# A change to a kernel

A Trainium2 kernel in Tile for eight cores. Each change is traced through the code before it is run; then its result is given, and at the end why.

## The inputs

From the reference program:

~~~python
kernel_name = 'mk_seq_preln_d1_jaxref_r8_8ba3ef'
~~~

The reference program's inputs, by name, type and shape, before any split over the cores:

~~~text
L0_attn_x: bfloat16 [4, 1024, 128]
L0_attn_Wq: bfloat16 [128, 128]
L0_attn_bq: bfloat16 [128]
L0_attn_Wk: bfloat16 [128, 128]
L0_attn_bk: bfloat16 [128]
L0_attn_Wv: bfloat16 [128, 128]
L0_attn_bv: bfloat16 [128]
L0_attn_Wo: bfloat16 [128, 128]
L0_attn_bo: bfloat16 [128]
L0_ffn_Wg: bfloat16 [128, 8]
L0_ffn_Ws1: bfloat16 [128, 256]
L0_ffn_Ws3: bfloat16 [128, 256]
L0_ffn_Ws2: bfloat16 [256, 128]
L0_ffn_We1: bfloat16 [8, 128, 256]
L0_ffn_We3: bfloat16 [8, 128, 256]
L0_ffn_We2: bfloat16 [8, 256, 128]
~~~

## The kernel

This version passes the check below.

~~~python
from contextlib import ExitStack
import ml_dtypes
import numpy as np
from concourse import bass, mybir
BF = mybir.dt.bfloat16
FH = mybir.dt.float16
F32 = mybir.dt.float32
ACT = mybir.ActivationFunctionType
ALU = mybir.AluOpType
ENG = mybir.EngineType
EPS = 1e-5
H, NS = 16, 4
MASKED = -60000.0
SCALE = 1.0 / float(np.sqrt(8.0))
def input_shard_spec():
    return {"L0_attn_x": (("core_a", "core_b"), None, None)}
def kernel(tc, ins, outs):
    nc = tc.nc
    out = outs[0]
    x = ins["L0_attn_x"]
    pid = nc.partition_id()
    par = nc.snap(pid & 1)
    k = np.arange(128)[:, None]
    i = np.arange(64)[None, :]
    masks = np.stack([np.where(k <= 2 * i + p, 0.0, MASKED) for p in range(2)], 0).astype(np.float16)
    mask_d = nc.inline_tensor(masks, name="causal_masks")
    hm = np.zeros((128, H, 128), np.float16)
    for h in range(H):
        hm[8 * h : 8 * h + 8, h, :] = 1.0
    hm_d = nc.inline_tensor(hm, name="head_masks")
    eyes = np.stack([np.eye(128, dtype=ml_dtypes.bfloat16).view(np.float16), np.eye(128, dtype=np.float16)], 1)
    id_d = nc.inline_tensor(eyes, name="idents_bf_fh")
    sel = np.zeros((8, 8, 128), np.float16)
    for e in range(8):
        sel[e, e, :] = 1.0
    sel_d = nc.inline_tensor(sel, name="expert_sel")
    with ExitStack() as st:
        cp = st.enter_context(tc.sbuf_pool(name="const", bufs=1))
        wk = st.enter_context(tc.sbuf_pool(name="work", bufs=2))
        pp = st.enter_context(tc.sbuf_pool(name="probs", bufs=8))
        sm = st.enter_context(tc.sbuf_pool(name="small", bufs=4))
        ff = st.enter_context(tc.sbuf_pool(name="ffn", bufs=4))
        psS = st.enter_context(tc.psum_pool(name="psS", bufs=2))
        psA = st.enter_context(tc.psum_pool(name="psA", bufs=1))
        psH = st.enter_context(tc.psum_pool(name="psH", bufs=2))
        x_sb = cp.tile([128, 8, 128], BF, name="x_sb")
        xv = x[0].rearrange("(s p) d -> p s d", p=128)
        idents = cp.tile([128, 2, 128], FH, name="idents")
        ident, idh = idents[:, 0, :].bitcast(BF), idents[:, 1, :]
        wraw = cp.tile([128, 4, 128], BF, name="wraw")
        bqk = cp.tile([128, 2], BF, name="bqk")
        hmask = cp.tile([128, H, 128], FH, name="hmask")
        bvo = cp.tile([128, 2, 128], BF, name="bvo")
        cmask = cp.tile([128, 64], FH, name="cmask")
        xq = cp.tile([128, NS, 128], BF, name="xq")
        wg = cp.tile([128, 8], BF, name="wg")
        esel = cp.tile([8, 8, 128], FH, name="esel")
        w1 = cp.tile([128, 9, 256], BF, name="w1")
        w3 = cp.tile([128, 9, 256], BF, name="w3")
        w2 = cp.tile([128, 9, 2, 128], BF, name="w2")
        def attn_in(nm):
            return ins["L0_attn_" + nm]
        def ffn_in(nm):
            return ins["L0_ffn_" + nm]
        nc.sync.dma_start(out=x_sb[:, 0:2, :], in_=xv[:, 0:2, :])
        nc.scalar.dma_start(out=idents[:], in_=id_d[:, :, :])
        nc.sync.dma_start(out=wraw[:, 0, :], in_=attn_in("Wq")[:, :])
        nc.scalar.dma_start(out=wraw[:, 1, :], in_=attn_in("Wk")[:, :])
        nc.sync.dma_start(out=hmask[:, 0:8, :], in_=hm_d[:, 0:8, :])
        nc.gpsimd.dma_start(out=bqk[:, 0:1], in_=attn_in("bq")[:, None])
        nc.gpsimd.dma_start(out=bqk[:, 1:2], in_=attn_in("bk")[:, None])
        nc.gpsimd.dma_start(out=cmask[:], in_=mask_d[bass.ds(par, 1), :, :].rearrange("o k i -> (o k) i"))
        nc.sync.dma_start(out=x_sb[:, 2:4, :], in_=xv[:, 2:4, :])
        nc.sync.dma_start(out=wraw[:, 2, :], in_=attn_in("Wv")[:, :])
        nc.sync.dma_start(out=bvo[:, 0, :], in_=attn_in("bv")[None, :].to_broadcast([128, 128]))
        nc.sync.dma_start(out=hmask[:, 8:16, :], in_=hm_d[:, 8:16, :])
        nc.sync.dma_start(out=x_sb[:, 4:8, :], in_=xv[:, 4:8, :])
        nc.sync.dma_start(out=wraw[:, 3, :], in_=attn_in("Wo")[:, :])
        nc.sync.dma_start(out=bvo[:, 1, :], in_=attn_in("bo")[None, :].to_broadcast([128, 128]))
        nc.gpsimd.dma_start(
            out=xq[:], in_=x[0].rearrange("(j p t) d -> p j t d", p=128, t=2)[:, :, bass.ds(par, 1), :].rearrange("p j t d -> p j (t d)")
        )
        nc.sync.dma_start(out=wg[:], in_=ffn_in("Wg")[:, :])
        nc.sync.dma_start(out=esel[:], in_=sel_d[:, :, :])
        nc.sync.dma_start(out=w1[:, 8, :], in_=ffn_in("Ws1")[:, :])
        nc.sync.dma_start(out=w3[:, 8, :], in_=ffn_in("Ws3")[:, :])
        nc.sync.dma_start(out=w2[:, 8], in_=ffn_in("Ws2").rearrange("(c f) d -> f c d", f=128))
        nc.sync.dma_start(out=w1[:, 0:8, :], in_=ffn_in("We1").rearrange("e d f -> d e f"))
        nc.sync.dma_start(out=w3[:, 0:8, :], in_=ffn_in("We3").rearrange("e d f -> d e f"))
        for c in range(2):
            nc.sync.dma_start(out=w2[:, 0:8, c, :], in_=ffn_in("We2").rearrange("e (c f) d -> c f e d", f=128)[c])
        nhalf = cp.tile([128, 8], F32, name="nhalf")
        vaug = cp.tile([128, 8, H, 9], BF, name="vaug")
        bqkf = cp.tile([128, 2], F32, name="bqkf")
        idf = cp.tile([128, 128], F32, name="idf")
        wT = cp.tile([128, 3, 128], BF, name="wT")
        woT = cp.tile([128, 128], F32, name="woT")
        epst = cp.tile([128, 1], F32, name="epst")
        xn = cp.tile([128, 8, 128], FH, name="xn")
        xT = cp.tile([128, 8, 128], FH, name="xT")
        kT = cp.tile([128, 8, 128], FH, name="kT")
        qm = [cp.tile([128, H, 128], FH, name=f"qm{j}") for j in range(NS)]
        mv = cp.tile([128, 8, 2], F32, name="mv")
        rstd = cp.tile([128, 8], F32, name="rstd")
        xb = cp.tile([128, NS, 128], F32, name="xb")
        osb = [cp.tile([128, 128], BF, name=f"osb{j}") for j in range(NS)]
        every = [cp.tile([128, 8, 128], BF, name=f"every{j}") for j in range(NS)]
        xTq = xT[:].rearrange("p s t -> p (s t)").rearrange("p (j i t) -> p j i t", j=NS, t=2)
        sched = tc.manual_schedule(engines={ENG.PE, ENG.Activation, ENG.DVE, ENG.Pool})
        st.enter_context(sched)
        qs = {}
        def bn(src, mvt):
            stt = sm.tile([128, 6], F32, name="bnst")
            nc.vector.bn_stats(stt[:], src)
            nc.vector.bn_aggr(mvt, stt[:])
        def p_stats(j):
            stt = sm.tile([128, 2, 6], F32, name="bnst2")
            for n in range(2):
                nc.vector.bn_stats(stt[:, n, :], x_sb[:, 2 * j + n, :])
            for n in range(2):
                nc.vector.bn_aggr(mv[:, 2 * j + n, :], stt[:, n, :])
        def p_rstd_pool(j):
            sl = slice(2 * j, 2 * j + 2)
            ve = sm.tile([128, 2], F32, name="ve")
            nc.vector.tensor_scalar_add(ve[:], mv[:, sl, 1], EPS)
            nc.gpsimd.tensor_tensor(rstd[:, sl], ve[:], nhalf[:, 0:2], ALU.pow)
        def p_xn(j, eng):
            for s in (2 * j, 2 * j + 1):
                eng.tensor_scalar(xn[:, s, :], x_sb[:, s, :], mv[:, s, 0:1], rstd[:, s : s + 1], ALU.subtract, ALU.mult)
        def p_xT(j):
            sl = slice(2 * j, 2 * j + 2)
            pt = psH.tile([128, 2, 128], FH, tag="hg", name="pt")
            for s in (2 * j, 2 * j + 1):
                nc.tensor.transpose(pt[:, s - 2 * j, :], xn[:, s, :], idh)
            nc.vector.tensor_copy(xT[:, sl, :], pt[:])
        def p_qk(j):
            sl = slice(2 * j, 2 * j + 2)
            pk = psH.tile([128, 512], F32, tag="hg", name="pk")
            nc.tensor.matmul(pk[:, 0:128], wT[:, 0, :], xTq[:, j, :, bass.ds(par, 1)], start=True, stop=True)
            nc.tensor.matmul(pk[:, 256:512], wT[:, 1, :], xT[:, sl, :], start=True, stop=True)
            q = wk.tile([128, 128], FH, name="q")
            qs[j] = q
            nc.vector.tensor_scalar_add(q[:], pk[:, 0:128], bqkf[:, 0:1])
            kp = pk[:, 256:512].rearrange("p (s t) -> p s t", s=2)
            if j == 0:
                nc.scalar.activation(kT[:, sl, :], kp, ACT.Identity, bias=bqkf[:, 1:2])
            else:
                nc.vector.tensor_scalar_add(kT[:, sl, :], kp, bqkf[:, 1:2])
        def p_qm(j, eng, h0, n):
            eng.tensor_tensor(qm[j][:, h0 : h0 + n, :], qs[j][:].unsqueeze(1).to_broadcast([128, n, 128]), hmask[:, h0 : h0 + n, :], ALU.mult)
        def p_v(j):
            pv_ = psH.tile([128, 2, 128], F32, tag="hg", name="pvp")
            for s in (2 * j, 2 * j + 1):
                nc.tensor.matmul(pv_[:, s - 2 * j, :], xT[:, s, :], wT[:, 2, :], start=True, stop=True)
            for s in (2 * j, 2 * j + 1):
                nc.vector.tensor_tensor(
                    vaug[:, s, :, 0:8],
                    pv_[:, s - 2 * j, :].rearrange("p (h d) -> p h d", h=H),
                    bvo[:, 0, :].rearrange("p (h d) -> p h d", h=H),
                    ALU.add,
                )
        units = []
        for j in range(NS):
            order = [2 * j, 2 * j + 1] + list(range(2 * j))
            for kb in order:
                if kb == 2 * j + 1:
                    units.append((j, kb, list(range(16)), 64))
                else:
                    units.append((j, kb, list(range(8)), 0))
                    units.append((j, kb, list(range(8, 16)), 0))
        n_u = len(units)
        s_tiles, p_tiles, pv_t = {}, {}, {}
        last_of = {j: max(u for u in range(n_u) if units[u][0] == j) for j in range(NS)}
        pv_left = {j: sum(len(un[2]) for un in units if un[0] == j) for j in range(NS)}
        pv_first = {j: True for j in range(NS)}
        def e_qk(u):
            j, kb, heads, c0 = units[u]
            n = len(heads)
            s = psS.tile([128, 1024], F32, tag="S", name="S")
            s_tiles[u] = s
            for g in range(2):
                hs = heads[g * n // 2 : (g + 1) * n // 2]
                m = kb >= 2 * j
                nc.tensor.matmul(
                    s[:, 512 * g : 512 * (g + 1)], kT[:, kb, :], qm[j][:, hs[0] : hs[-1] + 1, c0:128], start=True, stop=not m
                )
                if m:
                    sv = s[:, 512 * g : 512 * (g + 1)].rearrange("p (h q) -> p h q", h=n // 2)[:, :, 0:64]
                    nc.tensor.matmul(sv, idh, cmask[:].unsqueeze(1).to_broadcast([128, n // 2, 64]), start=False, stop=True)
        def e_exp(u):
            j, kb, heads, c0 = units[u]
            n, w = len(heads), 128 - c0
            p = pp.tile([128, n, w], BF, tag="P", name="P")
            p_tiles[u] = p
            nc.scalar.activation(p[:], s_tiles.pop(u)[:].rearrange("p (h q) -> p h q", h=n), ACT.Exp, scale=SCALE)
        def e_pv(u):
            j, kb, heads, c0 = units[u]
            if j not in pv_t:
                pv_t[j] = psA.tile([128, H, 9], F32, tag="pv", name="pv")
            p = p_tiles.pop(u)
            for a, h in enumerate(heads):
                pv_left[j] -= 1
                nc.tensor.matmul(
                    pv_t[j][c0:128, h, :], p[:, a, :], vaug[:, kb, h, :], start=pv_first[j], stop=pv_left[j] == 0, skip_group_check=True
                )
                pv_first[j] = False
        x1s, x2Ts, ys = {}, {}, {}
        def g_post(j):
            pv = pv_t[j]
            rl = sm.tile([128, H], F32, name="rl")
            nc.vector.reciprocal(rl[:], pv[:, :, 8])
            a = wk.tile([128, H, 8], F32, name="a")
            nc.vector.tensor_tensor(a[:], pv[:, :, 0:8], rl[:].unsqueeze(2).to_broadcast([128, H, 8]), ALU.mult)
            yield
            pt = psH.tile([128, 128], F32, tag="hg", name="pat")
            nc.tensor.transpose(pt[:], a[:].rearrange("p h d -> p (h d)"), idf[:])
            aT = wk.tile([128, 128], F32, name="aT")
            nc.vector.tensor_copy(aT[:], pt[:])
            yield
            po = psH.tile([128, 128], F32, tag="hg", name="po")
            nc.tensor.matmul(po[:], aT[:], woT[:], start=True, stop=True)
            x1 = wk.tile([128, 128], F32, name="x1")
            x1s[j] = x1
            nc.vector.tensor_tensor(x1[:], po[:], xb[:, j, :], ALU.add)
            mv2 = sm.tile([128, 2], F32, name="mv2")
            bn(x1[:], mv2[:])
            ve = sm.tile([128, 1], F32, name="ve2")
            nc.vector.tensor_scalar_add(ve[:], mv2[:, 1:2], EPS)
            r2 = sm.tile([128, 1], F32, name="r2")
            nc.gpsimd.tensor_tensor(r2[:], ve[:], nhalf[:, 0:1], ALU.pow)
            yield
            xn2 = wk.tile([128, 128], FH, name="xn2")
            nc.vector.tensor_scalar(xn2[:], x1[:], mv2[:, 0:1], r2[:], ALU.subtract, ALU.mult)
            pt2 = psH.tile([128, 128], FH, tag="hg", name="pt2")
            nc.tensor.transpose(pt2[:], xn2[:], idh)
            x2T = wk.tile([128, 9, 128], FH, name="x2T")
            x2Ts[j] = x2T
            nc.vector.tensor_copy(x2T[:, 8, :], pt2[:])
            yield
        def e_gate(j):
            x2T = x2Ts[j]
            pg = psH.tile([128, 8], F32, tag="hg", name="pg")
            nc.tensor.matmul(pg[:], x2T[:, 8, :], wg[:], start=True, stop=True)
            th = sm.tile([128, 8], F32, name="th")
            nc.scalar.activation(th[:], pg[:], ACT.Tanh, scale=0.5)
            return th
        def e_topk(th):
            g = sm.tile([128, 8], F32, name="g")
            nc.vector.tensor_scalar(g[:], th[:], 0.5, 0.5, ALU.mult, ALU.add)
            m8 = sm.tile([128, 8], F32, name="m8")
            nc.vector.max(m8[:], g[:])
            den = sm.tile([128, 1], F32, name="den")
            nc.vector.memset(m8[:, 2:8], -1.0)
            nc.vector.tensor_tensor(den[:], m8[:, 0:1], m8[:, 1:2], ALU.add)
            rest = sm.tile([128, 8], F32, name="rest")
            nc.vector.match_replace(rest[:], m8[:], g[:], 0.0)
            rden = sm.tile([128, 1], F32, name="rden")
            nc.vector.reciprocal(rden[:], den[:])
            seln = sm.tile([128, 8], F32, name="seln")
            nc.vector.tensor_tensor(seln[:], g[:], rest[:], ALU.subtract)
            wgt = sm.tile([128, 8], FH, name="wgt")
            nc.vector.tensor_scalar(wgt[:], seln[:], rden[:], None, ALU.mult)
            return wgt
        def e_wgt(wgt):
            pwt = psH.tile([8, 128], FH, tag="hg", name="pwt")
            nc.tensor.transpose(pwt[:], wgt[:], idh)
            wgT = sm.tile([8, 128], FH, name="wgT")
            nc.vector.tensor_copy(wgT[:], pwt[:])
            return wgT
        def e_wx(j, wgT, c):
            x2T = x2Ts[j]
            pb = psH.tile([128, 4, 128], F32, tag="hg", name="pb")
            for e in range(4):
                nc.tensor.matmul(pb[:, e, :], esel[:, 4 * c + e, :], wgT[:], start=True, stop=True)
            nc.vector.tensor_tensor(x2T[:, 4 * c : 4 * c + 4, :], pb[:], x2T[:, 8, :].unsqueeze(1).to_broadcast([128, 4, 128]), ALU.mult)
        def g_route(j):
            wgt = e_topk(e_gate(j))
            yield
            wgT = e_wgt(wgt)
            yield
            for c in range(2):
                e_wx(j, wgT, c)
                yield
        pend_w2 = []
        def flush_w2(keep=0):
            while len(pend_w2) > keep:
                pend_w2.pop(0)()
        def mm_h(o, j, e):
            for f in range(2):
                nc.tensor.matmul(o[:, f, :], w1[:, e, 128 * f : 128 * f + 128], x2Ts[j][:, 8, :], start=True, stop=True)
        def mm_g(o, j, e):
            for f in range(2):
                nc.tensor.matmul(o[:, f, :], w3[:, e, 128 * f : 128 * f + 128], x2Ts[j][:, e, :], start=True, stop=True)
        def mm_y(j, b, e):
            for f in range(2):
                nc.tensor.matmul(ys[j][:], b[:, f, :], w2[:, e, f, :], start=(e == 8 and f == 0), stop=(e == 7 and f == 1))
        def g_ffn_unit(j, e):
            if e == 8:
                ys[j] = psA.tile([128, 128], F32, tag="y", name="y")
            hg = psH.tile([128, 2, 2, 128], F32, tag="hg", name="hg")
            mm_h(hg[:, 0], j, e)
            mm_g(hg[:, 1], j, e)
            t = ff.tile([128, 2, 128], BF, name="t")
            nc.scalar.activation(t[:], hg[:, 0], ACT.Tanh, scale=0.5)
            a = ff.tile([128, 2, 128], BF, name="fa")
            nc.vector.scalar_tensor_tensor(a[:], t[:], 1.0, hg[:, 0], ALU.add, ALU.mult)
            b = ff.tile([128, 2, 128], BF, name="fb")
            nc.vector.tensor_tensor(b[:], a[:], hg[:, 1], ALU.mult)
            flush_w2(1)
            pend_w2.append(lambda: mm_y(j, b, e))
            yield
        def e_out(j, k):
            nc.vector.scalar_tensor_tensor(osb[j][:], ys[j][:], k, x1s[j][:], ALU.mult, ALU.add)
        def g_ffn(j):
            for e in (8, 0, 1, 2, 3, 4, 5, 6, 7):
                yield from g_ffn_unit(j, e)
            flush_w2()
            e_out(j, 1.0 / 6.0)
        def last_slot(j):
            for _ in g_post(j):
                pass
            th = e_gate(j)
            ys[j] = psA.tile([128, 128], F32, tag="y", name="y")
            silu, prod = {}, {}
            def e_silu(es, h):
                silu[es] = ff.tile([128, len(es), 2, 128], BF, name="tsilu")
                nc.scalar.activation(silu[es][:], h, ACT.Silu)
            def e_prod(es, g):
                prod[es] = ff.tile([128, len(es), 2, 128], BF, name="tprod")
                nc.vector.tensor_tensor(prod[es][:], silu[es][:], g, ALU.mult)
            def e_y(es):
                for n, e in enumerate(es):
                    mm_y(j, prod[es][:, n], e)
            hg = psH.tile([128, 2, 1, 2, 128], F32, tag="hg", name="hg8")
            mm_h(hg[:, 0, 0], j, 8)
            mm_g(hg[:, 1, 0], j, 8)
            pairs = ((0, 1), (2, 3), (4, 5), (6, 7))
            h_t, g_t = {}, {}
            def e_h(es):
                if es[0] < 4:
                    s = psS.tile([128, 2, 2, 2, 128], F32, tag="S", name="S")
                    h_t[es], g_t[es] = s[:, 0], s[:, 1]
                else:
                    h_t[es] = psA.tile([128, 2, 2, 128], F32, tag="pv", name="h45")[:] if es[0] == 4 else psS.tile([128, 2, 2, 2, 128], F32, tag="S", name="S")[:, 0]
                for n, e in enumerate(es):
                    mm_h(h_t[es][:, n], j, e)
                e_silu(es, h_t[es])
            def e_g(es):
                if es not in g_t:
                    g_t[es] = psH.tile([128, 2, 2, 128], F32, tag="hg", name="g2")[:]
                for n, e in enumerate(es):
                    mm_g(g_t[es][:, n], j, e)
                e_prod(es, g_t[es])
            e_silu((8,), hg[:, 0])
            for es in pairs[:3]:
                e_h(es)
            wgt = e_topk(th)
            e_prod((8,), hg[:, 1])
            wgT = e_wgt(wgt)
            e_wx(j, wgT, 0)
            e_wx(j, wgT, 1)
            e_y((8,))
            for n, es in enumerate(pairs):
                e_g(es)
                if n == 0:
                    e_h(pairs[3])
                if n > 0:
                    e_y(pairs[n - 1])
            e_y(pairs[3])
            e_out(j, 1.0 / 3.0)
        ov = out.rearrange("b (j p t) d -> j p b t d", j=NS, t=2)
        def send(j):
            inc = cc.remote_dma_broadcast_einops(every[j][:], osb[j][:], remote_sem=cc.sems[j], repeat="R p f -> S p R f")
            cc.wait_inc(cc.sems[j], inc, acquire=[every[j][:]])
            nc.sync.dma_start(out=ov[j], in_=every[j][:].rearrange("p (b t) d -> p b t d", t=2))
        cc = st.enter_context(tc.collective(replica_groups=[list(range(8))], shared_outs=[e[:] for e in every], sems=NS))
        warm = cp.tile([128, 512], FH, name="warm")
        nc.vector.memset(warm[:], 0.0)
        nc.vector.memset(epst[:], EPS)
        nc.gpsimd.memset(nhalf[:], -0.5)
        nc.gpsimd.memset(vaug[:, :, :, 8:9], 1.0)
        nc.gpsimd.tensor_copy(idf[:], ident)
        wps = psA.tile([128, 512], F32, tag="y", name="wps")
        def warm_up(n):
            for _ in range(n):
                nc.tensor.matmul(wps[:], warm[:, 0:128], warm[:], start=True, stop=True)
        def p_wT(n):
            pw = psH.tile([128, 128], BF, tag="hg", name="pw")
            nc.tensor.transpose(pw[:], wraw[:, n, :], ident)
            nc.vector.tensor_copy(woT[:] if n == 3 else wT[:, n, :], pw[:])
        warm_up(3)
        p_stats(0)
        sd = sm.tile([128, 2], F32, name="sd")
        nc.scalar.activation(sd[:], mv[:, 0:2, 1], ACT.Sqrt, bias=epst[:])
        nc.vector.reciprocal(rstd[:, 0:2], sd[:])
        pw = psH.tile([128, 2, 128], BF, tag="hg", name="pwqk")
        for n in range(2):
            nc.tensor.transpose(pw[:, n, :], wraw[:, n, :], ident)
        warm_up(1)
        nc.scalar.copy(wT[:, 0:2, :], pw[:])
        nc.scalar.preload_act_table(ACT.Exp)
        p_xn(0, nc.vector)
        nc.vector.tensor_copy(bqkf[:], bqk[:])
        p_xT(0)
        p_stats(1)
        p_rstd_pool(1)
        p_qk(0)
        p_qm(0, nc.vector, 0, 4)
        p_qm(0, nc.vector, 4, 4)
        e_qk(0)
        p_qm(0, nc.vector, 8, 8)
        e_qk(1)
        p_xn(1, nc.vector)
        p_wT(2)
        p_xT(1)
        p_v(0)
        p_qk(1)
        p_qm(1, nc.vector, 0, 4)
        p_qm(1, nc.vector, 4, 4)
        def g_prologue():
            p_stats(2)
            p_rstd_pool(2)
            yield
            p_qm(1, nc.vector, 8, 8)
            p_wT(3)
            yield
            p_v(1)
            p_xn(2, nc.vector)
            nc.gpsimd.tensor_tensor(xb[:], xq[:], bvo[:, 1, :].unsqueeze(1).to_broadcast([128, NS, 128]), ALU.add)
            yield
            p_xT(2)
            p_stats(3)
            p_rstd_pool(3)
            yield
            p_qk(2)
            p_qm(2, nc.gpsimd, 0, 4)
            yield
            p_qm(2, nc.gpsimd, 4, 4)
            p_xn(3, nc.vector)
            p_v(2)
            yield
            p_qm(2, nc.gpsimd, 8, 4)
            p_xT(3)
            yield
            p_qm(2, nc.gpsimd, 12, 4)
            p_qk(3)
            yield
            p_v(3)
            yield
            for g in range(0, H, 4):
                p_qm(3, nc.gpsimd, g, 4)
                yield
        pros, posts, ffns = [g_prologue()], [], []
        def step(queue):
            while queue:
                if next(queue[0], "end") != "end":
                    return True
                queue.pop(0)
            return False
        def g_slot_post(j):
            yield from g_post(j)
            yield from g_route(j)
            ffns.append(g_slot_ffn(j))
        def g_slot_ffn(j):
            yield from g_ffn(j)
            send(j)
        pend_pv = []
        for u in range(n_u):
            e_exp(u)
            if 2 <= u + 1 < n_u:
                e_qk(u + 1)
            pend_pv.append((u + (2 if u < 8 else 1), u))
            step(ffns)
            for dl, v in sorted(pend_pv):
                if dl <= u:
                    e_pv(v)
                    pend_pv.remove((dl, v))
                    if pv_left[units[v][0]] == 0 and units[v][0] < NS - 1:
                        posts.append(g_slot_post(units[v][0]))
                        step(posts)
            step(pros)
            step(posts)
        for dl, v in sorted(pend_pv):
            e_pv(v)
        while step(posts) or step(ffns):
            pass
        nc.scalar.preload_act_table_set("silu_and_others")
        last_slot(NS - 1)
        send(NS - 1)
~~~

## The check

Each version is built for the chip and then run in the instruction-level simulator with its race detector on. The run must end, and the outputs must be finite and agree with the reference within bounds. A version can fail by a data race, a semaphore race, a deadlock, NaN or inf, wrong values, a read of memory that it has not written, or a refusal by the build. The simulator fills memory that was never written with NaN and refuses most reads of bytes that still belong to an earlier tile. Tile gives a tile its slot at its first write; tiles of one tag take their slots in the order in which the code first writes them, while other ready work may be reordered; a deadlock over slots is found when the kernel is built.

## Change 1, to the kernel above

~~~diff
--- before.py
+++ after.py
@@ -42,6 +42,7 @@
         ff = st.enter_context(tc.sbuf_pool(name="ffn", bufs=4))
         psS = st.enter_context(tc.psum_pool(name="psS", bufs=2))
         psA = st.enter_context(tc.psum_pool(name="psA", bufs=1))
+        fb = st.enter_context(tc.sbuf_pool(name="ffnb", bufs=18))
         psH = st.enter_context(tc.psum_pool(name="psH", bufs=2))
         x_sb = cp.tile([128, 8, 128], BF, name="x_sb")
         xv = x[0].rearrange("(s p) d -> p s d", p=128)
@@ -67,8 +68,8 @@
         nc.sync.dma_start(out=wraw[:, 0, :], in_=attn_in("Wq")[:, :])
         nc.scalar.dma_start(out=wraw[:, 1, :], in_=attn_in("Wk")[:, :])
         nc.sync.dma_start(out=hmask[:, 0:8, :], in_=hm_d[:, 0:8, :])
-        nc.gpsimd.dma_start(out=bqk[:, 0:1], in_=attn_in("bq")[:, None])
-        nc.gpsimd.dma_start(out=bqk[:, 1:2], in_=attn_in("bk")[:, None])
+        nc.sync.dma_start(out=bqk[:, 0:1], in_=attn_in("bq")[:, None])
+        nc.sync.dma_start(out=bqk[:, 1:2], in_=attn_in("bk")[:, None])
         nc.gpsimd.dma_start(out=cmask[:], in_=mask_d[bass.ds(par, 1), :, :].rearrange("o k i -> (o k) i"))
         nc.sync.dma_start(out=x_sb[:, 2:4, :], in_=xv[:, 2:4, :])
         nc.sync.dma_start(out=wraw[:, 2, :], in_=attn_in("Wv")[:, :])
@@ -127,31 +128,36 @@
         def p_xn(j, eng):
             for s in (2 * j, 2 * j + 1):
                 eng.tensor_scalar(xn[:, s, :], x_sb[:, s, :], mv[:, s, 0:1], rstd[:, s : s + 1], ALU.subtract, ALU.mult)
-        def p_xT(j):
-            sl = slice(2 * j, 2 * j + 2)
+        def p_xT_mm(j):
             pt = psH.tile([128, 2, 128], FH, tag="hg", name="pt")
             for s in (2 * j, 2 * j + 1):
                 nc.tensor.transpose(pt[:, s - 2 * j, :], xn[:, s, :], idh)
-            nc.vector.tensor_copy(xT[:, sl, :], pt[:])
-        def p_qk(j):
-            sl = slice(2 * j, 2 * j + 2)
+            return pt
+        def p_xT_cp(j, pt):
+            nc.vector.tensor_copy(xT[:, 2 * j : 2 * j + 2, :], pt[:])
+        def p_qk_mm(j):
             pk = psH.tile([128, 512], F32, tag="hg", name="pk")
             nc.tensor.matmul(pk[:, 0:128], wT[:, 0, :], xTq[:, j, :, bass.ds(par, 1)], start=True, stop=True)
-            nc.tensor.matmul(pk[:, 256:512], wT[:, 1, :], xT[:, sl, :], start=True, stop=True)
+            nc.tensor.matmul(pk[:, 256:512], wT[:, 1, :], xT[:, 2 * j : 2 * j + 2, :], start=True, stop=True)
+            return pk
+        def p_qk_cp(j, pk):
             q = wk.tile([128, 128], FH, name="q")
             qs[j] = q
             nc.vector.tensor_scalar_add(q[:], pk[:, 0:128], bqkf[:, 0:1])
             kp = pk[:, 256:512].rearrange("p (s t) -> p s t", s=2)
+            kt = kT[:, 2 * j : 2 * j + 2, :]
             if j == 0:
-                nc.scalar.activation(kT[:, sl, :], kp, ACT.Identity, bias=bqkf[:, 1:2])
+                nc.scalar.activation(kt, kp, ACT.Identity, bias=bqkf[:, 1:2])
             else:
-                nc.vector.tensor_scalar_add(kT[:, sl, :], kp, bqkf[:, 1:2])
+                nc.vector.tensor_scalar_add(kt, kp, bqkf[:, 1:2])
         def p_qm(j, eng, h0, n):
             eng.tensor_tensor(qm[j][:, h0 : h0 + n, :], qs[j][:].unsqueeze(1).to_broadcast([128, n, 128]), hmask[:, h0 : h0 + n, :], ALU.mult)
-        def p_v(j):
+        def p_v_mm(j):
             pv_ = psH.tile([128, 2, 128], F32, tag="hg", name="pvp")
             for s in (2 * j, 2 * j + 1):
                 nc.tensor.matmul(pv_[:, s - 2 * j, :], xT[:, s, :], wT[:, 2, :], start=True, stop=True)
+            return pv_
+        def p_v_cp(j, pv_):
             for s in (2 * j, 2 * j + 1):
                 nc.vector.tensor_tensor(
                     vaug[:, s, :, 0:8],
@@ -159,6 +165,12 @@
                     bvo[:, 0, :].rearrange("p (h d) -> p h d", h=H),
                     ALU.add,
                 )
+        def p_wT_mm(n):
+            pw = psH.tile([128, 128], BF, tag="hg", name="pw")
+            nc.tensor.transpose(pw[:], wraw[:, n, :], ident)
+            return pw
+        def p_wT_cp(n, pw):
+            nc.vector.tensor_copy(woT[:] if n == 3 else wT[:, n, :], pw[:])
         units = []
         for j in range(NS):
             order = [2 * j, 2 * j + 1] + list(range(2 * j))
@@ -205,6 +217,8 @@
                 )
                 pv_first[j] = False
         x1s, x2Ts, ys = {}, {}, {}
+        def misc(shape, dt, name):
+            return psA.tile(shape, dt, tag="misc", name=name)
         def g_post(j):
             pv = pv_t[j]
             rl = sm.tile([128, H], F32, name="rl")
@@ -212,13 +226,14 @@
             a = wk.tile([128, H, 8], F32, name="a")
             nc.vector.tensor_tensor(a[:], pv[:, :, 0:8], rl[:].unsqueeze(2).to_broadcast([128, H, 8]), ALU.mult)
             yield
-            pt = psH.tile([128, 128], F32, tag="hg", name="pat")
+            pt = misc([128, 128], F32, "pat")
             nc.tensor.transpose(pt[:], a[:].rearrange("p h d -> p (h d)"), idf[:])
+            yield
             aT = wk.tile([128, 128], F32, name="aT")
             nc.vector.tensor_copy(aT[:], pt[:])
-            yield
-            po = psH.tile([128, 128], F32, tag="hg", name="po")
+            po = misc([128, 128], F32, "po")
             nc.tensor.matmul(po[:], aT[:], woT[:], start=True, stop=True)
+            yield
             x1 = wk.tile([128, 128], F32, name="x1")
             x1s[j] = x1
             nc.vector.tensor_tensor(x1[:], po[:], xb[:, j, :], ALU.add)
@@ -231,18 +246,20 @@
             yield
             xn2 = wk.tile([128, 128], FH, name="xn2")
             nc.vector.tensor_scalar(xn2[:], x1[:], mv2[:, 0:1], r2[:], ALU.subtract, ALU.mult)
-            pt2 = psH.tile([128, 128], FH, tag="hg", name="pt2")
+            pt2 = misc([128, 128], FH, "pt2")
             nc.tensor.transpose(pt2[:], xn2[:], idh)
+            yield
             x2T = wk.tile([128, 9, 128], FH, name="x2T")
             x2Ts[j] = x2T
             nc.vector.tensor_copy(x2T[:, 8, :], pt2[:])
-            yield
+            pg = misc([128, 8], F32, "pg")
+            pgs[j] = pg
+            nc.tensor.matmul(pg[:], x2T[:, 8, :], wg[:], start=True, stop=True)
+            yield
+        pgs = {}
         def e_gate(j):
-            x2T = x2Ts[j]
-            pg = psH.tile([128, 8], F32, tag="hg", name="pg")
-            nc.tensor.matmul(pg[:], x2T[:, 8, :], wg[:], start=True, stop=True)
             th = sm.tile([128, 8], F32, name="th")
-            nc.scalar.activation(th[:], pg[:], ACT.Tanh, scale=0.5)
+            nc.scalar.activation(th[:], pgs[j][:], ACT.Tanh, scale=0.5)
             return th
         def e_topk(th):
             g = sm.tile([128, 8], F32, name="g")
@@ -261,112 +278,145 @@
             wgt = sm.tile([128, 8], FH, name="wgt")
             nc.vector.tensor_scalar(wgt[:], seln[:], rden[:], None, ALU.mult)
             return wgt
-        def e_wgt(wgt):
-            pwt = psH.tile([8, 128], FH, tag="hg", name="pwt")
+        def e_wgt_mm(wgt):
+            pwt = misc([8, 128], FH, "pwt")
             nc.tensor.transpose(pwt[:], wgt[:], idh)
+            return pwt
+        def e_wgt_cp(pwt):
             wgT = sm.tile([8, 128], FH, name="wgT")
             nc.vector.tensor_copy(wgT[:], pwt[:])
             return wgT
-        def e_wx(j, wgT, c):
-            x2T = x2Ts[j]
+        def e_wx_mm(wgT, c):
             pb = psH.tile([128, 4, 128], F32, tag="hg", name="pb")
             for e in range(4):
                 nc.tensor.matmul(pb[:, e, :], esel[:, 4 * c + e, :], wgT[:], start=True, stop=True)
+            return pb
+        def e_wx(j, pb, c):
+            x2T = x2Ts[j]
             nc.vector.tensor_tensor(x2T[:, 4 * c : 4 * c + 4, :], pb[:], x2T[:, 8, :].unsqueeze(1).to_broadcast([128, 4, 128]), ALU.mult)
         def g_route(j):
-            wgt = e_topk(e_gate(j))
-            yield
-            wgT = e_wgt(wgt)
-            yield
-            for c in range(2):
-                e_wx(j, wgT, c)
-                yield
-        pend_w2 = []
-        def flush_w2(keep=0):
-            while len(pend_w2) > keep:
-                pend_w2.pop(0)()
+            th = e_gate(j)
+            yield
+            pwt = e_wgt_mm(e_topk(th))
+            yield
+            wgT = e_wgt_cp(pwt)
+            pb = e_wx_mm(wgT, 0)
+            yield
+            e_wx(j, pb, 0)
+            pb = e_wx_mm(wgT, 1)
+            yield
+            e_wx(j, pb, 1)
         def mm_h(o, j, e):
             for f in range(2):
                 nc.tensor.matmul(o[:, f, :], w1[:, e, 128 * f : 128 * f + 128], x2Ts[j][:, 8, :], start=True, stop=True)
         def mm_g(o, j, e):
             for f in range(2):
                 nc.tensor.matmul(o[:, f, :], w3[:, e, 128 * f : 128 * f + 128], x2Ts[j][:, e, :], start=True, stop=True)
-        def mm_y(j, b, e):
+        def mm_y(j, b, e, first, last):
             for f in range(2):
-                nc.tensor.matmul(ys[j][:], b[:, f, :], w2[:, e, f, :], start=(e == 8 and f == 0), stop=(e == 7 and f == 1))
-        def g_ffn_unit(j, e):
-            if e == 8:
-                ys[j] = psA.tile([128, 128], F32, tag="y", name="y")
+                nc.tensor.matmul(ys[j][:], b[:, f, :], w2[:, e, f, :], start=first and f == 0, stop=last and f == 1)
+        ORDER = (8, 0, 1, 2, 3, 4, 5, 6, 7)
+        prods = {}
+        def f_mm(j, e):
             hg = psH.tile([128, 2, 2, 128], F32, tag="hg", name="hg")
             mm_h(hg[:, 0], j, e)
             mm_g(hg[:, 1], j, e)
+            return hg
+        def f_tanh(hg):
             t = ff.tile([128, 2, 128], BF, name="t")
             nc.scalar.activation(t[:], hg[:, 0], ACT.Tanh, scale=0.5)
+            return t
+        def f_prod(j, e, hg, t):
             a = ff.tile([128, 2, 128], BF, name="fa")
             nc.vector.scalar_tensor_tensor(a[:], t[:], 1.0, hg[:, 0], ALU.add, ALU.mult)
-            b = ff.tile([128, 2, 128], BF, name="fb")
+            b = fb.tile([128, 2, 128], BF, name="fb")
             nc.vector.tensor_tensor(b[:], a[:], hg[:, 1], ALU.mult)
-            flush_w2(1)
-            pend_w2.append(lambda: mm_y(j, b, e))
-            yield
+            prods[j, e] = b[:]
         def e_out(j, k):
             nc.vector.scalar_tensor_tensor(osb[j][:], ys[j][:], k, x1s[j][:], ALU.mult, ALU.add)
-        def g_ffn(j):
-            for e in (8, 0, 1, 2, 3, 4, 5, 6, 7):
-                yield from g_ffn_unit(j, e)
-            flush_w2()
-            e_out(j, 1.0 / 6.0)
-        def last_slot(j):
-            for _ in g_post(j):
-                pass
+        def wide_h(s, j, es):
+            for n, e in enumerate(es):
+                mm_h(s[:, n], j, e)
+        def wide_g(s, j, es):
+            for n, e in enumerate(es):
+                mm_g(s[:, n], j, e)
+        def wide_silu(h, es):
+            a = ff.tile([128, len(es), 2, 128], BF, name="tsilu")
+            nc.scalar.activation(a[:], h[:, 0 : len(es)], ACT.Silu)
+            return a
+        def wide_prod(a, g, j, es, k):
+            b = ff.tile([128, len(es), 2, 128], BF, name="tprod")
+            nc.vector.scalar_tensor_tensor(b[:], a[:], k, g[:, 0 : len(es)], ALU.mult, ALU.mult)
+            for n, e in enumerate(es):
+                prods[j, e] = b[:, n]
+        def wide_tile():
+            s = psS.tile([128, 2, 2, 2, 128], F32, tag="S", name="S")
+            return s[:, 0], s[:, 1]
+        def tail(j, jp, left):
+            jobs = [left[n : n + 2] for n in range(0, len(left), 2)]
+            post = g_post(j)
+            def job(es):
+                h, g = wide_tile()
+                wide_h(h, jp, es)
+                wide_g(g, jp, es)
+                return es, g, wide_silu(h, es)
+            def job_end(es, g, a):
+                wide_prod(a, g, jp, es, 2.0)
+            next(post)
+            live = [job(es) for es in jobs[:2]]
+            next(post)
+            next(post)
+            next(post)
+            for jb in live:
+                job_end(*jb)
+            live = [job(es) for es in jobs[2:]]
+            next(post)
+            for jb in live:
+                job_end(*jb)
+            next(post)
             th = e_gate(j)
-            ys[j] = psA.tile([128, 128], F32, tag="y", name="y")
-            silu, prod = {}, {}
-            def e_silu(es, h):
-                silu[es] = ff.tile([128, len(es), 2, 128], BF, name="tsilu")
-                nc.scalar.activation(silu[es][:], h, ACT.Silu)
-            def e_prod(es, g):
-                prod[es] = ff.tile([128, len(es), 2, 128], BF, name="tprod")
-                nc.vector.tensor_tensor(prod[es][:], silu[es][:], g, ALU.mult)
-            def e_y(es):
-                for n, e in enumerate(es):
-                    mm_y(j, prod[es][:, n], e)
             hg = psH.tile([128, 2, 1, 2, 128], F32, tag="hg", name="hg8")
             mm_h(hg[:, 0, 0], j, 8)
             mm_g(hg[:, 1, 0], j, 8)
-            pairs = ((0, 1), (2, 3), (4, 5), (6, 7))
-            h_t, g_t = {}, {}
-            def e_h(es):
-                if es[0] < 4:
-                    s = psS.tile([128, 2, 2, 2, 128], F32, tag="S", name="S")
-                    h_t[es], g_t[es] = s[:, 0], s[:, 1]
-                else:
-                    h_t[es] = psA.tile([128, 2, 2, 128], F32, tag="pv", name="h45")[:] if es[0] == 4 else psS.tile([128, 2, 2, 2, 128], F32, tag="S", name="S")[:, 0]
-                for n, e in enumerate(es):
-                    mm_h(h_t[es][:, n], j, e)
-                e_silu(es, h_t[es])
-            def e_g(es):
-                if es not in g_t:
-                    g_t[es] = psH.tile([128, 2, 2, 128], F32, tag="hg", name="g2")[:]
-                for n, e in enumerate(es):
-                    mm_g(g_t[es][:, n], j, e)
-                e_prod(es, g_t[es])
-            e_silu((8,), hg[:, 0])
-            for es in pairs[:3]:
-                e_h(es)
+            pairs = [[0, 1], [2, 3], [4, 5], [6, 7]]
+            silu = [None] * 4
+            h_t, g_t = [None] * 4, [None] * 4
+            a8 = wide_silu(hg[:, 0], [8])
+            for n in range(2):
+                h_t[n], g_t[n] = wide_tile()
+                wide_h(h_t[n], j, pairs[n])
+                silu[n] = wide_silu(h_t[n], pairs[n])
+            if jp is not None:
+                ys[jp] = psA.tile([128, 128], F32, tag="pv", name="y_prev")
+                for e in ORDER:
+                    mm_y(jp, prods[jp, e], e, e == 8, e == 7)
             wgt = e_topk(th)
-            e_prod((8,), hg[:, 1])
-            wgT = e_wgt(wgt)
-            e_wx(j, wgT, 0)
-            e_wx(j, wgT, 1)
-            e_y((8,))
-            for n, es in enumerate(pairs):
-                e_g(es)
+            pwt = e_wgt_mm(wgt)
+            e_out(jp, 1.0 / 6.0)
+            send(jp)
+            wide_prod(a8, hg[:, 1], j, [8], 1.0)
+            wgT = e_wgt_cp(pwt)
+            for c in range(2):
+                e_wx(j, e_wx_mm(wgT, c), c)
+            h_t[2] = psA.tile([128, 2, 2, 128], F32, tag="pv", name="h45")[:]
+            wide_h(h_t[2], j, pairs[2])
+            silu[2] = wide_silu(h_t[2], pairs[2])
+            ys[j] = misc([128, 128], F32, "y")
+            mm_y(j, prods[j, 8], 8, True, False)
+            for n in range(4):
+                if n == 2:
+                    g_t[2] = psH.tile([128, 2, 2, 128], F32, tag="hg", name="g45")[:]
+                wide_g(g_t[n], j, pairs[n])
+                wide_prod(silu[n], g_t[n], j, pairs[n], 1.0)
                 if n == 0:
-                    e_h(pairs[3])
+                    h_t[3], g_t[3] = wide_tile()
+                    wide_h(h_t[3], j, pairs[3])
+                    silu[3] = wide_silu(h_t[3], pairs[3])
                 if n > 0:
-                    e_y(pairs[n - 1])
-            e_y(pairs[3])
+                    for e in pairs[n - 1]:
+                        mm_y(j, prods[j, e], e, False, False)
+            for e in pairs[3]:
+                mm_y(j, prods[j, e], e, False, e == 7)
             e_out(j, 1.0 / 3.0)
         ov = out.rearrange("b (j p t) d -> j p b t d", j=NS, t=2)
         def send(j):
@@ -380,14 +430,10 @@
         nc.gpsimd.memset(nhalf[:], -0.5)
         nc.gpsimd.memset(vaug[:, :, :, 8:9], 1.0)
         nc.gpsimd.tensor_copy(idf[:], ident)
-        wps = psA.tile([128, 512], F32, tag="y", name="wps")
+        wps = psA.tile([128, 512], F32, tag="misc", name="wps")
         def warm_up(n):
             for _ in range(n):
                 nc.tensor.matmul(wps[:], warm[:, 0:128], warm[:], start=True, stop=True)
-        def p_wT(n):
-            pw = psH.tile([128, 128], BF, tag="hg", name="pw")
-            nc.tensor.transpose(pw[:], wraw[:, n, :], ident)
-            nc.vector.tensor_copy(woT[:] if n == 3 else wT[:, n, :], pw[:])
         warm_up(3)
         p_stats(0)
         sd = sm.tile([128, 2], F32, name="sd")
@@ -400,90 +446,126 @@
         nc.scalar.copy(wT[:, 0:2, :], pw[:])
         nc.scalar.preload_act_table(ACT.Exp)
         p_xn(0, nc.vector)
-        nc.vector.tensor_copy(bqkf[:], bqk[:])
-        p_xT(0)
+        pt = p_xT_mm(0)
+        warm_up(1)
+        p_xT_cp(0, pt)
         p_stats(1)
         p_rstd_pool(1)
-        p_qk(0)
+        nc.vector.tensor_copy(bqkf[:], bqk[:])
+        pk = p_qk_mm(0)
+        warm_up(2)
+        p_qk_cp(0, pk)
         p_qm(0, nc.vector, 0, 4)
         p_qm(0, nc.vector, 4, 4)
         e_qk(0)
         p_qm(0, nc.vector, 8, 8)
+        p_xn(1, nc.vector)
         e_qk(1)
-        p_xn(1, nc.vector)
-        p_wT(2)
-        p_xT(1)
-        p_v(0)
-        p_qk(1)
+        pw = p_wT_mm(2)
+        pt = p_xT_mm(1)
+        p_wT_cp(2, pw)
+        p_xT_cp(1, pt)
+        pk = p_qk_mm(1)
+        pvp = p_v_mm(0)
+        p_qk_cp(1, pk)
         p_qm(1, nc.vector, 0, 4)
         p_qm(1, nc.vector, 4, 4)
+        p_v_cp(0, pvp)
         def g_prologue():
             p_stats(2)
             p_rstd_pool(2)
-            yield
             p_qm(1, nc.vector, 8, 8)
-            p_wT(3)
-            yield
-            p_v(1)
+            pw = p_wT_mm(3)
+            yield
+            p_wT_cp(3, pw)
             p_xn(2, nc.vector)
+            pvp = p_v_mm(1)
             nc.gpsimd.tensor_tensor(xb[:], xq[:], bvo[:, 1, :].unsqueeze(1).to_broadcast([128, NS, 128]), ALU.add)
             yield
-            p_xT(2)
+            p_v_cp(1, pvp)
+            pt = p_xT_mm(2)
+            yield
+            p_xT_cp(2, pt)
+            pk = p_qk_mm(2)
             p_stats(3)
             p_rstd_pool(3)
             yield
-            p_qk(2)
+            p_qk_cp(2, pk)
+            pvp = p_v_mm(2)
             p_qm(2, nc.gpsimd, 0, 4)
             yield
             p_qm(2, nc.gpsimd, 4, 4)
+            p_v_cp(2, pvp)
             p_xn(3, nc.vector)
-            p_v(2)
+            pt = p_xT_mm(3)
             yield
             p_qm(2, nc.gpsimd, 8, 4)
-            p_xT(3)
+            p_xT_cp(3, pt)
+            pk = p_qk_mm(3)
             yield
             p_qm(2, nc.gpsimd, 12, 4)
-            p_qk(3)
-            yield
-            p_v(3)
-            yield
+            p_qk_cp(3, pk)
+            pvp = p_v_mm(3)
+            yield
+            p_v_cp(3, pvp)
             for g in range(0, H, 4):
                 p_qm(3, nc.gpsimd, g, 4)
                 yield
-        pros, posts, ffns = [g_prologue()], [], []
+        pros, posts = [g_prologue()], []
         def step(queue):
             while queue:
                 if next(queue[0], "end") != "end":
                     return True
                 queue.pop(0)
             return False
+        todo = []
         def g_slot_post(j):
             yield from g_post(j)
             yield from g_route(j)
-            ffns.append(g_slot_ffn(j))
-        def g_slot_ffn(j):
-            yield from g_ffn(j)
-            send(j)
-        pend_pv = []
+            todo.extend((j, e) for e in ORDER)
+        RATE = [1 + (u % 3 == 0) for u in range(n_u)]
+        pend_pv, flight, y_jobs = [], [], []
         for u in range(n_u):
             e_exp(u)
+            ts = [(j, e, hg, f_tanh(hg)) for j, e, hg in flight]
             if 2 <= u + 1 < n_u:
                 e_qk(u + 1)
-            pend_pv.append((u + (2 if u < 8 else 1), u))
-            step(ffns)
+            fresh = any(w >= 0 and units[w][0] != units[u][0] for w in (u - 1, u - 2))
+            pend_pv.append((u + (2 if fresh or u < 8 else 1), u))
             for dl, v in sorted(pend_pv):
                 if dl <= u:
                     e_pv(v)
                     pend_pv.remove((dl, v))
                     if pv_left[units[v][0]] == 0 and units[v][0] < NS - 1:
                         posts.append(g_slot_post(units[v][0]))
-                        step(posts)
+                        next(posts[-1])
+            if y_jobs:
+                j = y_jobs[0]
+                if j not in ys:
+                    ys[j] = misc([128, 128], F32, "y")
+                    for e in ORDER[:5]:
+                        mm_y(j, prods[j, e], e, e == 8, False)
+                else:
+                    for e in ORDER[5:]:
+                        mm_y(j, prods[j, e], e, False, e == 7)
+                    e_out(j, 1.0 / 6.0)
+                    send(j)
+                    y_jobs.pop(0)
+            else:
+                step(posts)
+            for j, e, hg, t in ts:
+                f_prod(j, e, hg, t)
+                if e == 7:
+                    y_jobs.append(j)
             step(pros)
-            step(posts)
+            flight = []
+            for _ in range(RATE[u] if u < n_u - 1 else 0):
+                if todo:
+                    j, e = todo.pop(0)
+                    flight.append((j, e, f_mm(j, e)))
+        nc.scalar.preload_act_table_set("silu_and_others")
         for dl, v in sorted(pend_pv):
             e_pv(v)
-        while step(posts) or step(ffns):
-            pass
-        nc.scalar.preload_act_table_set("silu_and_others")
-        last_slot(NS - 1)
+        assert not posts and not y_jobs and all(j == NS - 2 for j, e in todo), (len(posts), y_jobs, todo)
+        tail(NS - 1, NS - 2, [e for j, e in todo])
         send(NS - 1)
~~~

### Trace

1. The hunks, in diff order.
   - New SBUF pool `fb`, `bufs=18`, tag `fb`, 512 B per slot.
   - The `bqk` loads move from gpsimd to sync.
   - `p_xT`, `p_qk`, `p_v` and `p_wT` split into a PE half and a copy half (tag `hg`, two banks).
   - `g_post` and the gate move their PSUM tiles to tag `misc` (psA, one slot), with more yields. `pg` is kept in `pgs`.
   - `g_route` is split. `f_mm`, `f_tanh` and `f_prod` replace `g_ffn_unit`. `prods` holds the products.
   - `tail` replaces `last_slot`. It takes the leftover experts of slot 2 in pairs (tags `S`, `tsilu`, `tprod`) and puts `y_prev` in tag `pv`.
   - `wps` moves to `misc`. The opening and prologue are reordered.
   - The main loop gets `RATE`, `fresh`, `flight`, `todo` and `y_jobs`.

2. PSUM: `S` is 4 KiB, two banks, times 2 slots = 4. `pv` takes 1, `misc` 1 and `hg` 2, so 8 of 8. `fb` adds 18*512 = 9,216 B and drops 4*512 from `ff`. The growth is small against an SBUF use far below 200 KiB. `bqk` on sync has no cast (BF to bf16 inputs as in the other loads), and `bqkf` copies it after both loads.

3. Opening and `hg`. Live tiles never exceed two: `pw` and `pt` are written, both copied, then `pk` and `pvp` are written, both copied before `g_prologue` writes its `pw`. `wT[:, 2]` is copied before `p_v_mm(0)`. `woT` is written at u=1 and used first at u=5. The last prologue `hg` read, `p_v_cp(3, pvp)`, is at u=8. `qm[1]` heads 8-15 come at u=0, before `e_qk(4)` at u=3. These close.

4. Units: slot 0 is u 0-2, slot 1 is 3-9, slot 2 is 10-20, slot 3 is 21-35, and `n_u` = 36. Deadlines: unit 2 at 4, unit 9 at 10, unit 20 at 21. The first PV of the next slot is at 5, 12 and 23. The `pv` bank is read by `next(posts[-1])` at 4, 10 and 21, always before the next slot writes it. In each slot the first PV matmul covers all 128 partitions with `start`, so later columns find clear bits. Closed.

5. Post steps. `g_post` has 6 yields and `g_route` 4, so a slot ends on the 11th call. Slot 0: calls 1 and 2 at u=4, call 3 at 5, ..., call 11 at 13. `step` then pops it and gives slot 1 its call 2 at u=13 (call 1 was at 10).
   Flights of slot 0 by `RATE`: u=13:1, 14:1, 15:2, 16:1, 17:1, 18:2, 19:1 = 9. Expert 7 is finished at u=20, after `step(posts)`, which was call 9 of slot 1.

6. Does `ys[0] = misc(...)` at u=21 take the bank from a tile still to be read? Call 9 begins with `wgT = e_wgt_cp(pwt)`, which reads the last `misc` tile. It leaves only `pb`, in `hg`. The new slot 2 post gets only call 1 at u=21, with no `misc` tile. Closed for slot 0.
   Slot 1: y at u=21 and 22 hold the posts back. Call 10 is at 23 and call 11 at 24, with slot 2's call 2 also at 24. Flights: 24:2, 25:1, 26:1, 27:2, 28:1, 29:1, 30:1 (`todo` runs out) = 9. Expert 7 is finished at u=31. Slot 2's calls 3..9 are at 25..31, so again `pwt` has been read when `ys[1]` is written at u=32. Closed.

7. What is left for the tail? y work at u=32 and 33 holds the posts again. Slot 2's call 10 is at u=34 and call 11 at u=35, which runs `todo.extend((j, e) for e in ORDER)`. At u=35 the flight loop is `RATE[u] if u < n_u - 1 else 0`, which is 0. So `todo` holds all nine slot-2 experts. The assert passes: `posts` was popped, `y_jobs` is empty, every j is 2.
   `left` = [8,0,1,2,3,4,5,6,7], so `jobs` has five entries: [8,0], [1,2], [3,4], [5,6], [7].

8. `live = [job(es) for es in jobs[2:]]` builds three jobs on two `S` slots. Does the third hang? Its matmuls on PE wait for job [3,4]'s tile, whose last reader is `job_end` on DVE. On DVE only `xn2` stands before that, and its inputs come from `po` and Pool, already issued. So DVE reaches `job_end` of [3,4], the bank is freed and PE goes on. `tsilu` has four slots; the fifth needs job [8,0]'s tile, read by the first `job_end`. Both close.

9. `tprod` has four slots as well (`ff`, `bufs=4`). Each `wide_prod` takes one, and `prods[j, e] = b[:, n]` keeps it in use until `mm_y(jp, prods[jp, e], ...)`. Jobs 1 to 4 fill the four slots. Job 5's `nc.vector.scalar_tensor_tensor(b[:], ...)` needs job 1's slot, whose readers are the `mm_y` matmuls of experts 8 and 0.

10. Can PE reach those matmuls while DVE waits? The trace order after the job-5 product is `next(post)`: DVE `tensor_copy(x2T[:, 8, :], pt2[:])`, then PE `matmul(pg[:], x2T[:, 8, :], ...)`. After that come `hg8`, two wide h tiles, and only then `y_prev`. PE and DVE are both listed in `tc.manual_schedule(engines=...)`, so each keeps the written order. DVE stands at the fifth `tprod`, so `x2T` is never copied. PE stands at `pg`, so `mm_y(2, ..., 8)` is never issued and the slot is never released. The cycle closes, on every timing: it is a matter of order and slot count.

11. Remaining places. `wide_prod` with 2.0 matches (tanh+1)*h = 2*silu, so 1/6 in `e_out` fits. Each `mm` output lies in one bank, and each DVE operation has one PSUM tensor input. In the tail `y_prev` follows the reads of `pv` by `g_post`, and `h45` follows `e_out(jp)`. `misc` y follows the `pwt` copy. No earlier fault is seen.

12. Forecast: the build finds a slot deadlock in `tail`, between the fifth `tprod` tile on DVE and the `y_prev` matmuls behind `pg` on PE. It rests on nine leftovers; eight would have fit. The remaining doubt is the count in steps 5 to 7 and the strictness of the manual order.

Verdict before the run: it deadlocks (chance of passing: 5 in 100).

### Result

The version deadlocked.

~~~text
concourse.bass_interp.DeadlockException: Deadlock detected!
Tile tprod_1392 (needed by I-1393, InstTensorScalarPtr from kernel.py::349) is waiting for a slot of tag 'tprod' (without tag= or offset=, a tile's tag is its name) of pool 'ffn' (bufs=4); all of that tag's slots are held by tprod_1351, tprod_1353, tprod_1388, tprod_1390.
If the tiles on a line above must be live at the same time, raise bufs= for their tag or give some of them another tag.
Core 0, ins I-1395, InstTensorCopy from kernel.py::254 deadlocked waiting for instruction I-1393, InstTensorScalarPtr from kernel.py::349 to start in instruction I-1395
Core 0, ins I-1397, InstMatmult from kernel.py::257 deadlocked waiting for instruction I-1395, InstTensorCopy from kernel.py::254 to complete in instruction I-1397
Core 0, ins I-1399, InstActivation from kernel.py::262 deadlocked waiting for instruction I-1397, InstMatmult from kernel.py::257 to complete in instruction I-1399
Core 0, ins I-1401, InstMatmult from kernel.py::311 deadlocked waiting for instruction I-1395, InstTensorCopy from kernel.py::254 to complete in instruction I-1401
Core 0, ins I-1401, InstMatmult from kernel.py::311 deadlocked waiting for instruction I-1397, InstMatmult from kernel.py::257 to start in instruction I-1401
Core 0, ins I-1402, InstMatmult from kernel.py::311 deadlocked waiting for instruction I-1395, InstTensorCopy from kernel.py::254 to complete in instruction I-1402
Core 0, ins I-1402, InstMatmult from kernel.py::311 deadlocked waiting for instruction I-1401, InstMatmult from kernel.py::311 to start in instruction I-1402
Core 0, ins I-1403, InstMatmult from kernel.py::314 deadlocked waiting for instruction I-1395, InstTensorCopy from kernel.py::254 to complete in instruction I-1403
Core 0, ins I-1403, InstMatmult from kernel.py::314 deadlocked waiting for instruction I-1402, InstMatmult from kernel.py::311 to start in instruction I-1403
[cut]
~~~

## Trying a fix

Steps 9 and 10 found it: `tprod_1392` is job [7]'s product, the four named holders are the earlier jobs' products, and I-1395 and I-1397 are the `x2T` copy and the `pg` matmul. The repair must supply a fifth `tprod` slot, which keeps all nine leftovers.

~~~diff
--- before.py
+++ after.py
@@ -40,5 +40,5 @@
         pp = st.enter_context(tc.sbuf_pool(name="probs", bufs=8))
         sm = st.enter_context(tc.sbuf_pool(name="small", bufs=4))
-        ff = st.enter_context(tc.sbuf_pool(name="ffn", bufs=4))
+        ff = st.enter_context(tc.sbuf_pool(name="ffn", bufs=5))
         psS = st.enter_context(tc.psum_pool(name="psS", bufs=2))
         psA = st.enter_context(tc.psum_pool(name="psA", bufs=1))
~~~

Five slots hold all five leftover products, so DVE reaches the `x2T` copy and PE reaches `y_prev`. The five later `tprod` tiles reuse slots whose readers, the `y_prev` matmuls, are written before them. One more slot for `t`, `fa`, `tsilu` and `tprod` costs 3,072 B per partition, which fits easily. The `S`, `hg`, `misc` and `pv` orders recount cleanly. The remaining risk is a race or wrong value that the deadlock hid. Chance of passing: 88 in 100.

The patched version passed the check.

The run confirms that five slots end the deadlock and that nothing behind it fails the check; the patched version was not run on a chip. The patch cures the fault, adds no order, and keeps all nine leftovers. It gives up 3,072 B per partition, of which only the 1,024 B for `tprod` serve the cure. By step 8's count, moving `tprod` alone to a pool with at least five slots would do as well; that was not run. The word "must" before the patch is too strong: writing the `y_prev` matmuls of the first job ahead of the fifth product, once `g_post` has read `pv`, would also break the cycle. That was not run either.

## Why change 1 failed

The deciding rule is that a slot returns only after its tile's last reader, while `tc.manual_schedule` keeps PE and DVE in written order.

The old `last_slot` also wrote five `tprod` tiles in four slots. There `e_y((8,))` and `e_y(pairs[n - 1])` consumed them as it went, so the first tile's readers stood ahead of the fifth product. `tail` puts every reader of the slot 2 products after the last instruction of `post`.

On a chip. The build stops while the instructions are being ordered, so no program exists and nothing reaches a chip.

The trace in hindsight. The forecast was right, and by the true cause. Step 10 decided it, resting on step 7's nine leftovers and step 9's four retained products.

The failing run settles both doubts of step 12, the leftover count and the strictness of the manual order. Step 2 called the SBUF use "far below 200 KiB" without a sum. The patched version built with 3,072 B more per partition, so space was no obstacle, though the run gives no total. Its pass also bears out step 11's finding of no earlier fault and step 8's closing for `S`, as far as the check can show. It does not test step 8's closing for `tsilu` with four slots, because `bufs=5` gives that tag a fifth slot too.

To carry over. When a change defers the readers of a tile behind other work under a manual schedule, count how many tiles of that tag are written before the last reader of the oldest one, and compare the count with the slots. If it is larger, check whether that reader's engine must first pass an instruction that waits, directly or through other engines, for the blocked writer.
